# Pre-norm gated scan with top-two routed and shared expert MLP

A Trainium2 kernel in raw Bass, and a series of changes to it. Each change is traced through the code, then its result is given.

The kernel runs five hand-synchronised engine queues that meet only through semaphores. A first loop over NC groups of four tiles normalises `resid`, projects and scans it, adds the result back, normalises again into `z_all` and takes router logits. A second run of slots, each 256 rows, applies the expert MLP: SA shared slots, ROUTED slots on sorted rows, then SBN shared slots, with every fp32 operand split into a high and a low float32r part. Weights are loaded into `raw` and split into two `w_hi`/`w_lo` buffers that the ROUTED slots use alternately. In the last shared slots Pool gathers expert rows into `got`, Vector mixes them into `resid`, and SP stores finished tiles.

## The inputs

The reference program's inputs, by name, type and shape:

~~~text
L0_attn_x: float32 [4, 1024, 256]
L0_attn_w_qkva: float32 [768, 256]
L0_attn_gamma: float32 [256]
L0_ffn_router_w: float32 [7, 256]
L0_ffn_w_gate: float32 [7, 256, 1024]
L0_ffn_w_up: float32 [7, 256, 1024]
L0_ffn_w_down: float32 [7, 1024, 256]
L0_ffn_sw_gate: float32 [1, 256, 1024]
L0_ffn_sw_up: float32 [1, 256, 1024]
L0_ffn_sw_down: float32 [1, 1024, 256]
~~~

## The kernel

This version passes the check below. Parts that the changes do not touch are left out, as marked.

~~~python
from contextlib import ExitStack
import concourse.bass as bass
from concourse import mybir
F32 = mybir.dt.float32
F32R = mybir.dt.float32r
I32 = mybir.dt.int32
ALU = mybir.AluOpType
ACT = mybir.ActivationFunctionType
AX_X = mybir.AxisListType.X
P = 128
SLOT = 256
EPS = 1e-5
TINY2 = 1e-24
LOWEST = -3.0e38
def preln_scan_moe_kernel(nc, x, w_qkva, gamma, router_w, w_gate, w_up, w_down,
                          sw_gate, sw_up, sw_down, out):
    B, S, D = x.shape
    E, _, H = w_gate.shape
    N = B * S
    TILES = N // P
    BT = S // P
    CH = 512
    CT = CH // P
    KD = D // P
    JH = H // P
    EP = 8
    TOP = 2
    ST = SLOT // P
    SHARED = N // SLOT
    SA = SHARED // 2
    SBN = SHARED - SA
    ROUTED = (TOP * N + E * (SLOT - 1)) // SLOT
    ROUTED += ROUTED % 2
    THR = N // SLOT
    ZEROS = 4
    PAIRS = JH // 2
    WPART = KD * H
# ... lines 38 to 40 left out
    z_dram = nc.dram_tensor("z_rows", [N, D], F32).ap()
    sorted_dram = nc.dram_tensor("sorted_rows", [ROUTED * SLOT, D], F32).ap()
    y_dram = nc.dram_tensor("expert_rows", [ROUTED * SLOT, D], F32).ap()
    def rows_of(dram, slot):
        return dram.rearrange("(s t p) d -> s p t d", p=P, t=ST)[bass.ds(slot, 1)].rearrange(
            "a p t d -> p (a t) d")
    with ExitStack() as ctx:
        base = [(nc.sbuf_base + 31) // 32 * 32]
        def place(name, shape, dtype=F32, at=None):
            free = 4
            for n in shape[1:]:
                free *= n
            if at is None:
                at = base[0]
                base[0] += (free + 31) // 32 * 32
            return nc.alloc_sbuf_tensor_at(name, shape, dtype, offset=at), at
        def sb(name, shape, dtype=F32, at=None):
            return place(name, shape, dtype, at)[0]
        resid = sb("resid", [P, TILES, D])
# ... lines 60 to 90 left out
        GR = 8
# ... lines 92 to 114 left out
        DESC, SLOTS, THRS = iota_f[:, 0:EP], iota_f[0:1, EP:EP + ROUTED], iota_f[:, 48:48 + THR]
        assert EP + ROUTED <= 48 and THR <= 16
        logits = sb("logits", [P, TILES, EP])
        first = sb("first", [P, TOP, TILES, EP])
        tmp = sb("tmp", [P, TILES, EP])
        count = sb("count", [P, EP, TILES])
        keep = sb("keep", [P, EP, TILES])
        top = sb("top", [P, TOP, TILES])
        col = sb("col", [P, TILES])
        gap = sb("gap", [P, TILES])
        mix = sb("mix", [P, TOP, TILES])
        n_slots = sb("n_slots", [P, EP])
        s_incl = sb("s_incl", [P, EP])
        s_base = sb("s_base", [P, EP])
        pos_f = sb("pos_f", [P, TILES])
        pos = sb("pos", [P, TOP, TILES], I32)
        owner_f = sb("owner_f", [1, ROUTED])
        owner = sb("owner", [1, ROUTED], I32)
        assert base[0] <= nc.sbuf_usable_end, base[0]
        ps = ctx.enter_context(nc.psum_tensor("ps", [P, 8, 512], F32))
        def sem(name):
            return ctx.enter_context(nc.semaphore(name))
        NC = N // CH
        x_in = [sem(f"x_in{g}") for g in range(NC)]
        small_in = sem("small_in")
        raw_in = [sem(f"raw_in{k}") for k in range(3)]
        consts = sem("consts")
        pool_step = sem("pool_step")
# ... lines 143 to 177 left out
        x_split = sem("x_split")
        whi_ready = [sem(f"whi_ready{k}") for k in range(3)]
        wlo_ready = [sem(f"wlo_ready{k}") for k in range(3)]
        gu_psum = sem("gu_psum")
        silu_ready = sem("silu_ready")
        gated = sem("gated")
        hhi_ready = sem("hhi_ready")
        h_ready = sem("h_ready")
        down_psum = sem("down_psum")
        down_free = sem("down_free")
        y_out = [sem("y_out0"), sem("y_out1")]
        got_in = [sem(f"got_in{k}") for k in range(GR)]
        mixed = sem("mixed")
        outs = sem("outs")
        POOL_LO = (0, 2)
        NB0 = SA + ROUTED
        block = ctx.enter_context(nc.Block())
        def raw_rows(gate, up, down):
            return (gate.rearrange("(k p) h -> p k h", p=P), up.rearrange("(k p) h -> p k h", p=P),
                    down.rearrange("(j p) d -> p j d", p=P))
        raw_v = [raw[:, 0, :].rearrange("p (k h) -> p k h", k=KD),
                 raw[:, 1, :].rearrange("p (k h) -> p k h", k=KD),
                 raw[:, 2, :].rearrange("p (j d) -> p j d", j=JH)]
        @block.sync
        def _(sp):
            for g in range(NC):
                sp.dma_start(resid[:, g * CT:(g + 1) * CT, :], x_t[:, g * CT:(g + 1) * CT, :]
                             ).then_inc(x_in[g], 16)
                if g == 0:
                    sp.wait_ge(small_in, 48)
            def load_x(n, slot, dram, par, at):
                sp.wait_ge(xT_psum, n + 1)
                sp.dma_start(x_rows[:, par, :, :], rows_of(dram, slot)).then_inc(x_ld[par], 16)
            for k, src in enumerate(raw_rows(sw_gate[0], sw_up[0], sw_down[0])):
                sp.dma_start(raw_v[k], src).then_inc(raw_in[k], 16)
            z_v = z_dram.rearrange("(g k p) d -> g p k d", p=P, k=CT)
            def store_z(g):
                sp.wait_ge(z_ready, g + 1)
                sp.dma_start(z_v[g], z_all[:, g * CT:(g + 1) * CT, :]).then_inc(z_out[g], 16)
            sp.wait_ge(zeros_made, 1)
            rows = sorted_dram.rearrange("(z k p) d -> z p k d", p=P, z=ZEROS)
            for z in range(ZEROS):
                sp.dma_start(rows[z], zeros[:, :].unsqueeze(1).broadcast_to([P, rows.shape[2], D])
                             ).then_inc(zero_in, 16)
            for g in range(NC - 1):
                store_z(g)
                if g == 0:
                    sp.wait_ge(z_out[0], 16)
                    for u in range(2):
                        load_x(u, u, z_dram, u, 0)
            def load_w(sources, m):
                for k, src in enumerate(sources):
                    sp.wait_ge(wlo_ready[k], m)
                    sp.dma_start(raw_v[k], src).then_inc(raw_in[k], 16)
            def load_expert(r, m):
                e = sp.value_load(owner[0:1, bass.ds(r, 1)], min_val=0, max_val=E - 1)
                def of(w):
                    return w[bass.ds(e, 1)].rearrange("a r c -> (a r) c")
                load_w(raw_rows(of(w_gate), of(w_up), of(w_down)), m)
            store_z(NC - 1)
            for g in range(1, NC):
                sp.wait_ge(z_out[g], 16)
            for u in range(2):
                load_x(2 + u, 2 + u, z_dram, u, 0)
            sp.wait_ge(routed, 2)
            load_expert(0, 1)
            with sp.Fori(2, SA // 2) as i:
                for u in range(2):
                    load_x(i * 2 + u, i * 2 + u, z_dram, u, i)
            sp.wait_ge(scat, 16 * TOP * TILES)
            with sp.Fori(0, ROUTED // 2 - 1) as i:
                for u in range(2):
                    load_x(i * 2 + (SA + u), i * 2 + u, sorted_dram, u, i)
                    load_expert(i * 2 + (u + 1), i * 2 + (u + 2))
            load_x(NB0 - 2, ROUTED - 2, sorted_dram, 0, 0)
            load_expert(ROUTED - 1, ROUTED)
            load_x(NB0 - 1, ROUTED - 1, sorted_dram, 1, 0)
            load_w(raw_rows(sw_gate[0], sw_up[0], sw_down[0]), ROUTED + 1)
            for u in range(2):
                load_x(NB0 + u, SA + u, z_dram, u, 0)
            def store(i):
                sp.wait_ge(mixed, i * 2 * GR + 2 * GR)
                sp.wait_ge(down_free, i * 2 + (NB0 + 3))
                for half in range(2):
                    t0 = i * CT + half * (TILES // 2)
                    sp.dma_start(out_t[:, bass.ds(t0, CT), :], resid[:, bass.ds(t0, CT), :]
                                 ).then_inc(outs, 16)
            with sp.Fori(0, SBN // 2 - 1) as i:
                for u in range(2):
                    load_x(i * 2 + (NB0 + 2 + u), i * 2 + (SA + 2 + u), z_dram, u, i)
                store(i)
            store(SBN // 2 - 1)
            sp.wait_ge(outs, 16 * SBN)
            for u in range(2):
                sp.wait_ge(y_out[u], 16 + 16 * (ROUTED // 2))
            sp.wait_ge(zero_in, 16 * ZEROS)
        @block.gpsimd
        def _(pool):
            made = [0]
            def own(ins):
                made[0] += 1
                ins.then_inc(pool_step, 1)
            def step(ins):
                own(ins)
                pool.wait_ge(pool_step, made[0])
            own(pool.memset(ident[:, :], 0.0))
# ... lines 284 to 296 left out
            def inv_sqrt(out, a):
                step(pool.tensor_tensor(out, a, power[:, :], ALU.pow))
            def scales1(g):
                ts = slice(g * CT, (g + 1) * CT)
                pool.wait_ge(mv1_ready, g + 1)
                var, mean = mv1[:, ts, 1], mv1[:, ts, 0]
                step(pool.tensor_tensor(p_var[:, :], var, eps[:, :], ALU.add))
                inv_sqrt(p_rstd[:, :], p_var[:, :])
                step(pool.tensor_tensor(p_len[:, :], var, p_rstd[:, :], ALU.mult))
                step(pool.tensor_tensor(p_len[:, :], p_len[:, :], p_rstd[:, :], ALU.mult))
                step(pool.tensor_scalar(p_len[:, :], p_len[:, :], float(D), TINY2, ALU.mult, ALU.max))
                inv_sqrt(p_var[:, :], p_len[:, :])
                step(pool.tensor_tensor(p_var[:, :], p_var[:, :], p_rstd[:, :], ALU.mult))
                step(pool.tensor_scalar(scale1[:, ts], p_var[:, :], float(D) ** 0.5, None, ALU.mult))
                step(pool.tensor_tensor(p_len[:, :], mean, scale1[:, ts], ALU.mult))
                pool.tensor_scalar(bias1[:, ts], p_len[:, :], -1.0, None, ALU.mult
                                   ).then_inc(scaled1, 1)
                pool.wait_ge(scaled1, g + 1)
            def scales2(g):
                ts = slice(g * CT, (g + 1) * CT)
                pool.wait_ge(mv2_ready, g + 1)
                step(pool.tensor_tensor(p_var[:, :], mv2[:, ts, 1], eps[:, :], ALU.add))
                inv_sqrt(scale2[:, ts], p_var[:, :])
                step(pool.tensor_tensor(p_len[:, :], mv2[:, ts, 0], scale2[:, ts], ALU.mult))
                pool.tensor_scalar(bias2[:, ts], p_len[:, :], -1.0, None, ALU.mult
                                   ).then_inc(scaled2, 1)
                pool.wait_ge(scaled2, g + 1)
            def split_lo(k, m, buf):
                pool.wait_ge(whi_ready[k], m + 1)
                pool.tensor_tensor(w_lo[buf][:, k, :], raw[:, k, :], w_hi[buf][:, k, :].bitcast(F32),
                                   ALU.subtract).then_inc(wlo_ready[k], 1)
            pool.wait_ge(pool_step, made[0])
            for g in range(4):
                scales1(g)
            for g in range(NC):
                if g >= 1:
                    scales2(g - 1)
                if g + 4 < NC:
                    scales1(g + 4)
                if 4 <= g < 7:
                    split_lo(g - 4, 0, 0)
            scales2(NC - 1)
            pool.wait_ge(z_ready, NC)
            pool.wait_ge(zero_in, ZEROS * 16)
            pool.wait_ge(routed, 2)
            for t in range(TILES):
                for k in range(TOP):
                    pool.indirect_dma_start(
                        sorted_dram, bass.IndirectOffsetOnAxis(ap=pos[:, k, t:t + 1], axis=0),
                        z_all[:, t, :], None, bounds_check=ROUTED * SLOT - 1).then_inc(scat, 16)
            for k in POOL_LO:
                split_lo(k, 1, 1)
            with pool.Fori(0, ROUTED // 2) as i:
                for u in range(2):
                    for k in POOL_LO:
                        split_lo(k, i * 2 + (u + 2), u)
            for u in range(2):
                pool.wait_ge(y_out[u], 16 + 16 * (ROUTED // 2))
            for i in range(TILES // GR):
                for r in range(GR):
                    t = i * CT + r % CT + (r // CT) * (TILES // 2)
                    if i:
                        pool.wait_ge(mixed, TOP * ((i - 1) * GR + r + 1))
                    for k in range(TOP):
                        pool.indirect_dma_start(
                            got[:, r, k, :], None, y_dram,
                            bass.IndirectOffsetOnAxis(ap=pos[:, k, t:t + 1], axis=0),
                            bounds_check=ROUTED * SLOT - 1).then_inc(got_in[r], 16)
        @block.scalar
        def _(act):
            for k, (dst, src) in enumerate((
                    (w_nat[:, :, :], w_qkva.rearrange("(e p) d -> p e d", p=P)),
# ... lines 369 to 371 left out
            def h_rows(g):
                act.wait_ge(scaled1, g + 1)
                for t in range(g * CT, (g + 1) * CT):
                    last = act.activation(z_all[:, t, :], resid[:, t, :], ACT.Identity,
                                          scale=scale1[:, t:t + 1], bias=bias1[:, t:t + 1])
                last.then_inc(h_ready1, 1)
            act.wait_ge(consts, 3)
            act.activation(gT[:, :], ones[:, 0:KD], ACT.Sigmoid).then_inc(warm, 1)
            h_rows(0)
            act.wait_ge(prep, 1)
            act.wait_ge(warm, 1)
            act.activation(gT[:, :], ps[:, 6, 0:KD], ACT.Copy).then_inc(prep_done, 1)
            act.activation(rT[:, :, 0:E], ps[:, 7, 0:KD * E].rearrange("p (k e) -> p k e", k=KD),
                           ACT.Copy).then_inc(prep_done, 1)
            act.wait_ge(prep_done, 1)
            for k in range(KD):
                act.activation(wT_32[:, k, :].rearrange("p (a n) -> p a n", a=2),
                               ps[:, 2 * k:2 * k + 2, 0:3 * P], ACT.Copy,
                               scale=gT[:, k:k + 1]).then_inc(prep_done, 1)
            act.wait_ge(prep_done, 2 + KD)
            act.activation(wT_hi[:, :, :], wT_32[:, :, :], ACT.Copy).then_inc(prep_done, 1)
            def x_hi(n, par):
                act.wait_ge(xT_psum, n + 3)
                act.activation(xs_hi[:, par, :, :], ps[:, 6, :].rearrange("p (k n) -> p k n", k=KD),
                               ACT.Copy).then_inc(xhi_ready, 1)
            def z_rows(g):
                act.wait_ge(scaled2, g + 1)
                for t in range(g * CT, (g + 1) * CT):
                    last = act.activation(z_all[:, t, :], resid[:, t, :], ACT.Identity,
                                          scale=scale2[:, t:t + 1], bias=bias2[:, t:t + 1])
                last.then_inc(z_ready, 1)
            def h_hi_part(g):
                act.wait_ge(hT_psum, g + 1)
                if g >= 2:
                    act.wait_ge(q_psum, g - 1)
                act.activation(hT_hi[:, g % 2, :, :], ps[:, 0:2, :], ACT.Copy
                               ).then_inc(hT_rounded, 1)
            def zT_copy(g, bank):
                act.wait_ge(zT_psum, g + 1)
                if g >= 1:
                    act.wait_ge(lg_psum, g)
                act.activation(zT[g][:, :, :], ps[:, bank:bank + 2, :], ACT.Copy).then_inc(zT_ready, 1)
            h_hi_part(0)
            h_rows(1)
            for g in range(NC):
# ... lines 417 to 424 left out
                if g + 1 < NC:
                    h_hi_part(g + 1)
                else:
                    x_hi(0, 0)
                if g >= 1:
                    z_rows(g - 1)
                if g >= 2:
                    zT_copy(g - 2, 0)
                if 4 <= g < 7:
                    act.wait_ge(raw_in[g - 4], 16)
                    act.activation(w_hi[0][:, g - 4, :], raw[:, g - 4, :], ACT.Copy
                                   ).then_inc(whi_ready[g - 4], 1)
            zT_copy(NC - 2, 4)
            def slot(n, u, r=None, m=None, load=None, last=False, between=()):
                for p in range(PAIRS):
                    q = n * PAIRS + p
                    par = p % 2
                    act.wait_ge(gu_psum, q + 1)
                    act.activation(silu[:, par, :, :], ps[:, 2 * par:2 * par + 2, 0:SLOT], ACT.Silu
                                   ).then_inc(silu_ready, 1)
                    act.wait_ge(gated, q + 3)
                    if p == 0:
                        act.wait_ge(down_psum, n + 1)
                    act.activation(h_hi[:, 2 * p:2 * p + 2, :], h32[:, par, :, :], ACT.Copy
                                   ).then_inc(hhi_ready, 1)
                    if p in between:
                        between[p]()
                if not last:
                    x_hi(n + 1, 1 - u)
                if m is not None:
                    act.wait_ge(raw_in[2], load)
                    act.activation(w_hi[u][:, 2, :], raw[:, 2, :], ACT.Copy).then_inc(whi_ready[2], 1)
                if r is not None:
                    act.wait_ge(down_psum, n + 2)
                    act.wait_ge(y_out[u], r)
                    act.activation(y_rows[:, u, :, :], ps[:, 4:6, 0:D], ACT.Copy
                                   ).then_inc(down_free, 1)
                    act.wait_ge(down_free, n + 2)
                    act.dma_start(rows_of(y_dram, n - SA), y_rows[:, u, :, :]).then_inc(y_out[u], 16)
            slot(0, 0, between={0: lambda: z_rows(NC - 1), 2: lambda: zT_copy(NC - 1, 4)})
            slot(1, 1)
            act.wait_ge(gap_ready, 1)
            act.activation(mix[:, 0, :], gap[:, :], ACT.Sigmoid).then_inc(mix_ready, 1)
            act.activation(mix[:, 1, :], gap[:, :], ACT.Sigmoid, scale=-1.0).then_inc(mix_ready, 1)
            with act.Fori(1, SA // 2 - 1) as i:
                for u in range(2):
                    slot(i * 2 + u, u)
            slot(SA - 2, 0)
            act.wait_ge(scat, 16 * TOP * TILES)
            slot(SA - 1, 1, m=1, load=32)
            with act.Fori(0, ROUTED // 2) as i:
                for u in range(2):
                    slot(i * 2 + (SA + u), u, r=i * 16 + 16, m=i * 2 + (2 + u),
                         load=i * 32 + (48 + 16 * u))
            with act.Fori(0, SBN // 2 - 1) as i:
                for u in range(2):
                    slot(i * 2 + (NB0 + u), u)
            slot(NB0 + SBN - 2, 0)
            slot(NB0 + SBN - 1, 1, last=True)
        @block.tensor
        def _(pe):
            pe.wait_ge(consts, 3)
            pe.wait_ge(small_in, 48)
# ... lines 488 to 496 left out
            def turn(g, bank, signal):
                for kd in range(KD):
                    for k in range(CT):
                        last = pe.transpose(ps[:, bank + kd, k * P:(k + 1) * P],
                                            z_all[:, g * CT + k, kd * P:(kd + 1) * P], ident[:, :])
                last.then_inc(signal, 1)
            def turn_h(g):
                pe.wait_ge(h_ready1, g + 1)
                if g >= 1:
                    pe.wait_ge(hT_split, g)
                if g >= 4:
                    pe.wait_ge(lg_ready, g - 3)
                turn(g, 0, hT_psum)
            def turn_z(g, bank):
                pe.wait_ge(z_ready, g + 1)
                if g >= 1:
                    pe.wait_ge(lg_ready, g)
                turn(g, bank, zT_psum)
            def route(g, bank):
                pe.wait_ge(zT_ready, g + 1)
                if g >= 1:
                    pe.wait_ge(lg_ready, g)
                for k in range(CT):
                    for kd in range(KD):
                        last = pe.matmul(ps[:, bank, k * EP:k * EP + E],
                                         zT[g][:, kd, k * P:(k + 1) * P], rT[:, kd, 0:E],
                                         start=kd == 0, stop=kd == KD - 1)
                last.then_inc(lg_psum, 1)
            def project(g, part, bank, signal):
                c = g % 2
                for e in range(KD):
                    at = (part * KD + e) * P
                    terms = [(w, h, kd) for kd in range(KD)
                             for w, h in ((wT_hi, hT_hi), (wT_hi, hT_lo), (wT_lo, hT_hi))]
                    for i, (w, h, kd) in enumerate(terms):
                        last = pe.matmul(ps[:, bank + e, :], w[:, kd, at:at + P], h[:, c, kd, :],
                                         start=i == 0, stop=i == len(terms) - 1)
                last.then_inc(signal, 1)
            def turn_back(g, bank):
                pe.wait_ge(o_ready, g + 1)
                if g >= 1:
                    pe.wait_ge(res_ready, g)
                for k in range(CT):
                    for e in range(KD):
                        at = (k % 2) * D + e * P
                        last = pe.transpose(ps[:, bank + k // 2, at:at + P],
                                            y_sb[:, g % 2, e, k * P:(k + 1) * P], ident[:, :])
                last.then_inc(o_psum, 1)
            def turn_x(n, u, nth):
                pe.wait_ge(x_ld[u], nth)
                for t in range(ST):
                    for kd in range(KD):
                        last = pe.transpose(ps[:, 6, kd * SLOT + t * P:kd * SLOT + (t + 1) * P],
                                            x_rows[:, u, t, kd * P:(kd + 1) * P], ident[:, :])
                last.then_inc(xT_psum, 1)
# ... lines 552 to 581 left out
            def last_route():
                pe.wait_ge(res_ready, NC)
                route(NC - 2, 7)
            def last_turn():
                pe.wait_ge(zT_ready, NC - 1)
                turn_z(NC - 1, 4)
            def ranks():
                pe.wait_ge(hot, 1)
                flat = tmp[:, :, :].rearrange("p t e -> p (t e)")
                pe.matmul(ps[:, 7, 0:TILES * EP], below[:, :], flat, start=True, stop=True)
                pe.matmul(ps[:, 7, TILES * EP:2 * TILES * EP], ones[:, :], flat, start=True, stop=True
                          ).then_inc(pre_psum, 1)
            def slot(n, u, buf, nth, m=None, last_slot=False, between=()):
                pe.wait_ge(x_split, n + 1)
                if m is not None:
                    for k in range(2):
                        pe.wait_ge(wlo_ready[k], m + 1)
                hi, lo = w_hi[buf], w_lo[buf]
                for p in range(PAIRS):
                    q = n * PAIRS + p
                    pe.wait_ge(gated, q + 1)
                    for j in (2 * p, 2 * p + 1):
                        for part in range(2):
                            o = ps[:, 2 * (p % 2) + j % 2, part * SLOT:(part + 1) * SLOT]
                            at = [kd * H + j * P for kd in range(KD)]
                            terms = [(w, xx, kd) for kd in range(KD)
                                     for w, xx in ((hi, xs_hi), (hi, xs_lo), (lo, xs_hi))]
                            for i, (w, xx, kd) in enumerate(terms):
                                last = pe.matmul(o, w[:, part, at[kd]:at[kd] + P], xx[:, u, kd, :],
                                                 start=i == 0, stop=i == len(terms) - 1)
                    last.then_inc(gu_psum, 1)
                    if p in between:
                        between[p]()
                if not last_slot:
                    turn_x(n + 1, 1 - u, nth)
                if "down" in between:
                    between["down"]()
                if m is not None:
                    pe.wait_ge(wlo_ready[2], m + 1)
                pe.wait_ge(down_free, n + 1)
                for p in range(PAIRS):
                    pe.wait_ge(h_ready, n * PAIRS + (p + 3))
                    for j in (2 * p, 2 * p + 1):
                        for t in range(ST):
                            terms = ((h_hi, hi), (h_hi, lo), (h_lo, hi))
                            for i, (hh, w) in enumerate(terms):
                                last = pe.matmul(ps[:, 4 + t, 0:D], hh[:, j, t * P:(t + 1) * P],
                                                 w[:, 2, j * D:(j + 1) * D],
                                                 start=j == 0 and i == 0,
                                                 stop=j == JH - 1 and i == len(terms) - 1)
                last.then_inc(down_psum, 1)
            for k in range(3):
                pe.wait_ge(wlo_ready[k], 1)
            slot(0, 0, 0, 16, between={0: last_route, 2: last_turn, "down": lambda: route(NC - 1, 7)})
            slot(1, 1, 0, 32, between={0: ranks})
            with pe.Fori(1, SA // 2) as i:
                slot(i * 2, 0, 0, i * 16 + 16)
                slot(i * 2 + 1, 1, 0, i * 16 + 32)
            R0 = SA // 2
            with pe.Fori(0, ROUTED // 2) as i:
                slot(i * 2 + SA, 0, 1, i * 16 + 16 * (R0 + 1), m=i * 2 + 1)
                slot(i * 2 + (SA + 1), 1, 0, i * 16 + 16 * (R0 + 2), m=i * 2 + 2)
            B0 = NB0 // 2
            with pe.Fori(0, SBN // 2 - 1) as i:
                slot(i * 2 + NB0, 0, 1, i * 16 + 16 * (B0 + 1), m=ROUTED + 1)
                slot(i * 2 + (NB0 + 1), 1, 1, i * 16 + 16 * (B0 + 2))
            slot(NB0 + SBN - 2, 0, 1, 16 * (B0 + SBN // 2))
            slot(NB0 + SBN - 1, 1, 1, None, last_slot=True)
        @block.vector
        def _(dve):
            for s, n in ((xT_psum, 2), (gated, 2), (h_ready, 2), (down_psum, 1), (down_free, 1), (y_out[0], 16), (y_out[1], 16)):
                dve.sem_inc(s, n)
            made = [0]
            def step(ins):
                made[0] += 1
                ins.then_inc(dve_step, 1)
                dve.wait_ge(dve_step, made[0])
            dve.memset(zeros[:, :], 0.0).then_inc(zeros_made, 1)
# ... lines 660 to 662 left out
            def statistics(g, stats, mv, signal):
                if g >= 1:
                    dve.wait_ge(signal, g)
                for k in range(CT):
                    last = dve.bn_stats(stats[:, k, :], resid[:, g * CT + k, :])
                step(last)
                for k in range(CT):
                    last = dve.bn_aggr(mv[:, g * CT + k, :], stats[:, k, :])
                last.then_inc(signal, 1)
            def statistics1(g):
                dve.wait_ge(x_in[g], 16)
                statistics(g, stats1, mv1, mv1_ready)
            def h_lo_part(g):
                dve.wait_ge(hT_rounded, g + 1)
                dve.tensor_tensor(hT_lo[:, g % 2, :, :], ps[:, 0:2, :],
                                  hT_hi[:, g % 2, :, :].bitcast(F32), ALU.subtract
                                  ).then_inc(hT_split, 1)
            def residual(g, bank=6):
                dve.wait_ge(o_psum, g + 1)
                rows = resid[:, g * CT:(g + 1) * CT, :]
                dve.tensor_tensor(rows, ps[:, bank:bank + 2, :].rearrange("p b (k d) -> p (b k) d", d=D), rows,
                                  ALU.add).then_inc(res_ready, 1)
                dve.wait_ge(res_ready, g + 1)
                statistics(g, stats2, mv2, mv2_ready)
            def take_logits(g, bank):
                dve.wait_ge(lg_psum, g + 1)
                dve.tensor_copy(logits[:, g * CT:(g + 1) * CT, 0:E],
                                ps[:, bank, 0:CT * EP].rearrange("p (k e) -> p k e", e=EP)[:, :, 0:E]
                                ).then_inc(lg_ready, 1)
# ... lines 692 to 704 left out
            def times_q(g):
                c, q = g % 2, 2 + 2 * (g % 2)
                dve.wait_ge(q_psum, g + 1)
                dve.tensor_tensor(y_sb[:, c, :, :], ps[:, q:q + 2, :], y_sb[:, c, :, :], ALU.mult
                                  ).then_inc(o_ready, 1)
            def x_lo(n, par):
                dve.wait_ge(xhi_ready, n + 1)
                dve.tensor_tensor(xs_lo[:, par, :, :], ps[:, 6, :].rearrange("p (k n) -> p k n", k=KD),
                                  xs_hi[:, par, :, :].bitcast(F32), ALU.subtract).then_inc(x_split, 1)
            statistics1(0)
            statistics1(1)
            dve.wait_ge(prep_done, 3 + KD)
            dve.tensor_tensor(wT_lo[:, :, :], wT_32[:, :, :], wT_hi[:, :, :].bitcast(F32), ALU.subtract
                              ).then_inc(wT_split, 1)
            h_lo_part(0)
            dve.wait_ge(wT_split, 1)
            for g in range(2, 4):
                statistics1(g)
            for g in range(NC):
                if g >= 1:
                    residual(g - 1)
                if g >= 3:
                    take_logits(g - 3, 0)
                scan(g)
                if g + 1 < NC:
                    h_lo_part(g + 1)
                else:
                    x_lo(0, 0)
                times_q(g)
                if g + 4 < NC:
                    statistics1(g + 4)
            take_logits(NC - 3, 0)
            residual(NC - 1, 2)
            def over_experts(a):
                return a.unsqueeze(2).broadcast_to([P, TILES, EP])
            desc = DESC.unsqueeze(1).broadcast_to([P, TILES, EP])
            def choose(k):
                if k == 0:
                    dve.wait_ge(lg_ready, NC)
                    dve.wait_ge(consts, 3)
                step(dve.tensor_reduce(top[:, k, :], logits[:, :, :], AX_X, ALU.max))
                step(dve.tensor_tensor(tmp[:, :, :], logits[:, :, :], over_experts(top[:, k, :]),
                                       ALU.is_equal))
                step(dve.tensor_tensor(tmp[:, :, :], tmp[:, :, :], desc, ALU.mult))
                step(dve.tensor_reduce(col[:, :], tmp[:, :, :], AX_X, ALU.max))
                step(dve.tensor_tensor(first[:, k, :, :], over_experts(col[:, :]), desc, ALU.is_equal))
# ... lines 751 to 759 left out
            def rank():
# ... lines 761 to 778 left out
                step(dve.tensor_tensor(tmp[:, :, :], before, count[:, :, :].rearrange("p e t -> p t e"),
                                       ALU.add))
                for k in range(TOP):
                    step(dve.tensor_tensor(first[:, k, :, :], first[:, k, :, :], tmp[:, :, :], ALU.mult))
                    step(dve.tensor_reduce(pos_f[:, :], first[:, k, :, :], AX_X, ALU.add))
                    ins = dve.tensor_copy(pos[:, k, :], pos_f[:, :])
                    if k < TOP - 1:
                        step(ins)
                ins.then_inc(routed, 1)
                dve.tensor_tensor(owner_c[:, :, :], s_incl[0:1, 0:E].unsqueeze(1).broadcast_to([1, ROUTED, E]),
                                  SLOTS.unsqueeze(2).broadcast_to([1, ROUTED, E]), ALU.is_le
                                  ).then_inc(dve_step, 1)
                made[0] += 1
                dve.wait_ge(dve_step, made[0])
                step(dve.tensor_reduce(owner_f[:, :], owner_c[:, :, :], AX_X, ALU.add))
                step(dve.tensor_scalar(owner_f[:, :], owner_f[:, :], float(E - 1), None, ALU.min))
                dve.tensor_copy(owner[:, :], owner_f[:, :]).then_inc(routed, 1)
            def mix_tile(r, k, t, n_mixed, n_got):
                if k == 0:
                    dve.wait_ge(got_in[r], n_got)
                else:
                    dve.wait_ge(mixed, n_mixed)
                row = resid[:, bass.ds(t, 1), :]
                dve.scalar_tensor_tensor(out=row, in0=got[:, r, k:k + 1, :],
                                         scalar=mix[:, k, bass.ds(t, 1)], in1=row,
                                         op0=ALU.mult, op1=ALU.add).then_inc(mixed, 1)
            def split_hi(k, m, buf, load):
                dve.wait_ge(raw_in[k], load)
                dve.tensor_copy(w_hi[buf][:, k, :], raw[:, k, :]).then_inc(whi_ready[k], 1)
            def split_lo(k, m, buf, half):
                cols = slice(half * WPART // 2, (half + 1) * WPART // 2)
                dve.wait_ge(whi_ready[k], m + 1)
                ins = dve.tensor_tensor(w_lo[buf][:, k, cols], raw[:, k, cols],
                                        w_hi[buf][:, k, cols].bitcast(F32), ALU.subtract)
                if half:
                    ins.then_inc(wlo_ready[k], 1)
            def slot(n, u, m=None, load=None, shared=None, back=None, last=False, between=()):
                for p in range(PAIRS):
                    q = n * PAIRS + p
                    par = p % 2
                    dve.wait_ge(silu_ready, q + 1)
                    dve.wait_ge(h_ready, q + 1)
                    dve.tensor_tensor(h32[:, par, :, :], ps[:, 2 * par:2 * par + 2, SLOT:2 * SLOT],
                                      silu[:, par, :, :], ALU.mult).then_inc(gated, 1)
                    if m is not None and p < 2:
                        dve.wait_ge(gu_psum, n * PAIRS)
                        split_hi(p, m, u, load)
                    if back is not None:
                        r = u * CT + p
                        t = back * CT + (p + u * (TILES // 2))
                        done = back * (TOP * GR) + (TOP * r + 1)
                        mix_tile(r, 0, t, None, back * (16 * TOP) + 16 * TOP)
                    if m is not None and p >= 2:
                        split_lo(1, m, u, p - 2)
                    dve.wait_ge(hhi_ready, q + 1)
                    dve.tensor_tensor(h_lo[:, 2 * p:2 * p + 2, :], h32[:, par, :, :],
                                      h_hi[:, 2 * p:2 * p + 2, :].bitcast(F32), ALU.subtract
                                      ).then_inc(h_ready, 1)
                    if back is not None:
                        mix_tile(r, 1, t, done, None)
                    if p in between:
                        between[p]()
                if not last:
                    x_lo(n + 1, 1 - u)
                if "down" in between:
                    between["down"]()
                if shared is not None:
                    dve.wait_ge(down_psum, n + 2)
                    if back is not None:
                        dve.wait_ge(mixed, back * (TOP * GR) + TOP * CT * (u + 1))
                    rows = resid[:, bass.ds(shared, ST), :]
                    dve.tensor_tensor(rows, ps[:, 4:6, 0:D], rows, ALU.add).then_inc(down_free, 1)
                    dve.wait_ge(down_free, n + 2)
            def choices():
                take_logits(NC - 1, 7)
                for k in range(TOP):
                    choose(k)
            slot(0, 0, shared=0, between={0: lambda: take_logits(NC - 2, 7), "down": choices})
            slot(1, 1, shared=ST, between={"down": rank})
            with dve.Fori(1, SA // 2 - 1) as i:
                for u in range(2):
                    slot(i * 2 + u, u, shared=i * (2 * ST) + u * ST)
            slot(SA - 2, 0, shared=(SA - 2) * ST)
            dve.wait_ge(scat, 16 * TOP * TILES)
            slot(SA - 1, 1, m=1, load=32, shared=(SA - 1) * ST)
            with dve.Fori(0, ROUTED // 2) as i:
                for u in range(2):
                    slot(i * 2 + (SA + u), u, m=i * 2 + (2 + u), load=i * 32 + (48 + 16 * u))
            dve.wait_ge(mix_ready, TOP)
            with dve.Fori(0, SBN // 2 - 1) as i:
                for u in range(2):
# ... lines 870 to 873 left out
_INS = ['L0_attn_x', 'L0_attn_w_qkva', 'L0_attn_gamma', 'L0_ffn_router_w', 'L0_ffn_w_gate',
        'L0_ffn_w_up', 'L0_ffn_w_down', 'L0_ffn_sw_gate', 'L0_ffn_sw_up', 'L0_ffn_sw_down']
def kernel(**inputs):
# ... lines 877 to 882 left out
    for name in _INS:
        a = _np.ascontiguousarray(inputs[name])
        arrays[f"in_{name}_dram"] = a
        args.append(nc.dram_tensor(f"in_{name}_dram", a.shape, _mybir.dt.from_np(a.dtype), kind="ExternalInput").ap())
    shape = inputs['L0_attn_x'].shape
    args.append(nc.dram_tensor("out_0_dram", shape, _mybir.dt.float32, kind="ExternalOutput").ap())
# ... lines 889 to 892 left out
~~~

## The check

Each version is built for the chip and then run in the instruction-level simulator with its race detector on. The run must end, and the outputs must be finite and agree with the reference within bounds. A version can fail by a data race (a PSUM bank conflict among them), a semaphore race, a deadlock, NaN or inf, wrong values, a read of memory that it has not written, or a refusal by the build. The simulator fills memory that was never written with NaN and refuses most reads of bytes that still belong to an earlier tile.

## Change 1, to the kernel above

~~~diff
--- before.py
+++ after.py
@@ -435,7 +435,7 @@
                     act.activation(w_hi[0][:, g - 4, :], raw[:, g - 4, :], ACT.Copy
                                    ).then_inc(whi_ready[g - 4], 1)
             zT_copy(NC - 2, 4)
-            def slot(n, u, r=None, m=None, load=None, last=False, between=()):
+            def slot(n, u, r=None, last=False, between=()):
                 for p in range(PAIRS):
                     q = n * PAIRS + p
                     par = p % 2
@@ -451,9 +451,6 @@
                         between[p]()
                 if not last:
                     x_hi(n + 1, 1 - u)
-                if m is not None:
-                    act.wait_ge(raw_in[2], load)
-                    act.activation(w_hi[u][:, 2, :], raw[:, 2, :], ACT.Copy).then_inc(whi_ready[2], 1)
                 if r is not None:
                     act.wait_ge(down_psum, n + 2)
                     act.wait_ge(y_out[u], r)
@@ -466,16 +463,12 @@
             act.wait_ge(gap_ready, 1)
             act.activation(mix[:, 0, :], gap[:, :], ACT.Sigmoid).then_inc(mix_ready, 1)
             act.activation(mix[:, 1, :], gap[:, :], ACT.Sigmoid, scale=-1.0).then_inc(mix_ready, 1)
-            with act.Fori(1, SA // 2 - 1) as i:
+            with act.Fori(1, SA // 2) as i:
                 for u in range(2):
                     slot(i * 2 + u, u)
-            slot(SA - 2, 0)
-            act.wait_ge(scat, 16 * TOP * TILES)
-            slot(SA - 1, 1, m=1, load=32)
             with act.Fori(0, ROUTED // 2) as i:
                 for u in range(2):
-                    slot(i * 2 + (SA + u), u, r=i * 16 + 16, m=i * 2 + (2 + u),
-                         load=i * 32 + (48 + 16 * u))
+                    slot(i * 2 + (SA + u), u, r=i * 16 + 16)
             with act.Fori(0, SBN // 2 - 1) as i:
                 for u in range(2):
                     slot(i * 2 + (NB0 + u), u)
@@ -642,8 +635,10 @@
                 slot(i * 2 + SA, 0, 1, i * 16 + 16 * (R0 + 1), m=i * 2 + 1)
                 slot(i * 2 + (SA + 1), 1, 0, i * 16 + 16 * (R0 + 2), m=i * 2 + 2)
             B0 = NB0 // 2
+            for k in range(3):
+                pe.wait_ge(wlo_ready[k], ROUTED + 2)
             with pe.Fori(0, SBN // 2 - 1) as i:
-                slot(i * 2 + NB0, 0, 1, i * 16 + 16 * (B0 + 1), m=ROUTED + 1)
+                slot(i * 2 + NB0, 0, 1, i * 16 + 16 * (B0 + 1))
                 slot(i * 2 + (NB0 + 1), 1, 1, i * 16 + 16 * (B0 + 2))
             slot(NB0 + SBN - 2, 0, 1, 16 * (B0 + SBN // 2))
             slot(NB0 + SBN - 1, 1, 1, None, last_slot=True)
@@ -718,8 +713,7 @@
                               ).then_inc(wT_split, 1)
             h_lo_part(0)
             dve.wait_ge(wT_split, 1)
-            for g in range(2, 4):
-                statistics1(g)
+            statistics1(2)
             for g in range(NC):
                 if g >= 1:
                     residual(g - 1)
@@ -731,8 +725,8 @@
                 else:
                     x_lo(0, 0)
                 times_q(g)
-                if g + 4 < NC:
-                    statistics1(g + 4)
+                if g + 3 < NC:
+                    statistics1(g + 3)
             take_logits(NC - 3, 0)
             residual(NC - 1, 2)
             def over_experts(a):
@@ -805,13 +799,10 @@
             def split_hi(k, m, buf, load):
                 dve.wait_ge(raw_in[k], load)
                 dve.tensor_copy(w_hi[buf][:, k, :], raw[:, k, :]).then_inc(whi_ready[k], 1)
-            def split_lo(k, m, buf, half):
-                cols = slice(half * WPART // 2, (half + 1) * WPART // 2)
+            def split_lo(k, m, buf):
                 dve.wait_ge(whi_ready[k], m + 1)
-                ins = dve.tensor_tensor(w_lo[buf][:, k, cols], raw[:, k, cols],
-                                        w_hi[buf][:, k, cols].bitcast(F32), ALU.subtract)
-                if half:
-                    ins.then_inc(wlo_ready[k], 1)
+                dve.tensor_tensor(w_lo[buf][:, k, :], raw[:, k, :], w_hi[buf][:, k, :].bitcast(F32),
+                                  ALU.subtract).then_inc(wlo_ready[k], 1)
             def slot(n, u, m=None, load=None, shared=None, back=None, last=False, between=()):
                 for p in range(PAIRS):
                     q = n * PAIRS + p
@@ -820,16 +811,17 @@
                     dve.wait_ge(h_ready, q + 1)
                     dve.tensor_tensor(h32[:, par, :, :], ps[:, 2 * par:2 * par + 2, SLOT:2 * SLOT],
                                       silu[:, par, :, :], ALU.mult).then_inc(gated, 1)
-                    if m is not None and p < 2:
-                        dve.wait_ge(gu_psum, n * PAIRS)
+                    if m is not None and p < 3:
+                        if p < 2:
+                            dve.wait_ge(gu_psum, n * PAIRS)
+                        else:
+                            dve.wait_ge(down_psum, n + 1)
                         split_hi(p, m, u, load)
                     if back is not None:
                         r = u * CT + p
                         t = back * CT + (p + u * (TILES // 2))
                         done = back * (TOP * GR) + (TOP * r + 1)
                         mix_tile(r, 0, t, None, back * (16 * TOP) + 16 * TOP)
-                    if m is not None and p >= 2:
-                        split_lo(1, m, u, p - 2)
                     dve.wait_ge(hhi_ready, q + 1)
                     dve.tensor_tensor(h_lo[:, 2 * p:2 * p + 2, :], h32[:, par, :, :],
                                       h_hi[:, 2 * p:2 * p + 2, :].bitcast(F32), ALU.subtract
@@ -838,6 +830,8 @@
                         mix_tile(r, 1, t, done, None)
                     if p in between:
                         between[p]()
+                if m is not None:
+                    split_lo(1, m, u)
                 if not last:
                     x_lo(n + 1, 1 - u)
                 if "down" in between:
~~~

The change moves the rounding of weight part 2 from the Scalar engine to the Vector engine's `split_hi`, makes `split_lo` one instruction, hoists the tensor engine's last `wlo_ready` waits, and runs `statistics1` three groups ahead. Two things are to be checked: whether Pool's `scales1`, still four groups ahead, always gets `mv1_ready` without a cycle of waits, and whether `w_hi[u][:, 2, :]` is overwritten only after its last `down_psum` reader.

`statistics1` covers groups 0 to 2 before Vector's loop and group g+3 at the end of trip g, so Pool's `scales1(g + 4)` waits for the end of Vector's trip g+1. For `h_lo_part(g + 2)` that trip needs `h_hi_part(g + 2)`, which Scalar has behind `h_rows(g + 3)`, hence `scaled1` of g+4. Scalar has `z_rows(g - 1)` ahead of `h_hi_part(g + 2)`, hence `scaled2` of g. Pool posts these in `scales1(g + 3)`, one trip earlier or before the loop, and in `scales2(g - 1)`, just before the wait. `scales1(3)` waits on trip 0, which needs `scaled1` of 3, posted by `scales1(2)`. No circle closes.

`down_psum` starts at 1, and PE slot n-1 raises it to n+1 on its last down matmul. The Trainium skill (TensorE: Matmul & The Clock Gate) states that matmuls complete in program order. Vector's branch for p of 2 waits for n+1 before `split_hi` writes buffer u. Slot SA-1 reads buffer 0, SA buffer 1, SA+1 buffer 0, so from slot SA on the buffer refilled in slot n was last read in slot n-1, and the overwrite follows that read. Slot SA-1 makes the first write to buffer 1, behind the `scat` wait that Vector keeps.

Verdict: it passes the check.

Result: the version passed the check.

## Change 2, on top of change 1

~~~diff
--- before.py
+++ after.py
@@ -255,19 +255,21 @@
             load_w(raw_rows(sw_gate[0], sw_up[0], sw_down[0]), ROUTED + 1)
             for u in range(2):
                 load_x(NB0 + u, SA + u, z_dram, u, 0)
-            def store(i):
-                sp.wait_ge(mixed, i * 2 * GR + 2 * GR)
-                sp.wait_ge(down_free, i * 2 + (NB0 + 3))
+            def store(j):
+                sp.wait_ge(mixed, j * (2 * TOP * ST) + 2 * TOP * ST)
                 for half in range(2):
-                    t0 = i * CT + half * (TILES // 2)
-                    sp.dma_start(out_t[:, bass.ds(t0, CT), :], resid[:, bass.ds(t0, CT), :]
+                    if half:
+                        sp.wait_ge(down_free, j + (NB0 + 2))
+                    t0 = j * ST + half * (TILES // 2)
+                    sp.dma_start(out_t[:, bass.ds(t0, ST), :], resid[:, bass.ds(t0, ST), :]
                                  ).then_inc(outs, 16)
             with sp.Fori(0, SBN // 2 - 1) as i:
                 for u in range(2):
                     load_x(i * 2 + (NB0 + 2 + u), i * 2 + (SA + 2 + u), z_dram, u, i)
-                store(i)
-            store(SBN // 2 - 1)
-            sp.wait_ge(outs, 16 * SBN)
+                    store(i * 2 + u)
+            for u in range(2):
+                store(SBN - 2 + u)
+            sp.wait_ge(outs, 2 * 16 * SBN)
             for u in range(2):
                 sp.wait_ge(y_out[u], 16 + 16 * (ROUTED // 2))
             sp.wait_ge(zero_in, 16 * ZEROS)
@@ -326,13 +328,13 @@
                 pool.tensor_tensor(w_lo[buf][:, k, :], raw[:, k, :], w_hi[buf][:, k, :].bitcast(F32),
                                    ALU.subtract).then_inc(wlo_ready[k], 1)
             pool.wait_ge(pool_step, made[0])
-            for g in range(4):
+            for g in range(3):
                 scales1(g)
             for g in range(NC):
                 if g >= 1:
                     scales2(g - 1)
-                if g + 4 < NC:
-                    scales1(g + 4)
+                if g + 3 < NC:
+                    scales1(g + 3)
                 if 4 <= g < 7:
                     split_lo(g - 4, 0, 0)
             scales2(NC - 1)
~~~

The change makes `store(j)` send `ST` tiles from each half of `resid` for each of the last SBN shared slots, doubles the final `outs` count, and runs Pool's `scales1` three groups ahead. Two things are to be checked: whether the `mixed` count awaited in `store(j)` means that the tiles it sends from both halves are mixed, and whether Pool's new order of `scales1` and `scales2` leaves no cycle of waits.

`mix_tile` keeps `r = u * CT + p` and `t = back * CT + (p + u * (TILES // 2))`. A slot with u = 0 mixes r = 0 to 3, four tiles of the first half; the slot with u = 1 mixes r = 4 to 7, four tiles of the second half. Each tile gives two increments. `store(0)` waits for `mixed` of 8, which is reached by first-half tiles alone. Its second copy also waits for `down_free` of NB0+2: one starting credit plus slots 0 to NB0. It then reads tiles TILES//2 and TILES//2+1, which are r = 4 and 5.

Those tiles get their first mixing by increments 9 and 11, in slot NB0+1. There `mix_tile` waits for `got_in[r]` at k = 0 and for `mixed` at k = 1. The `scalar_tensor_tensor` write for r = 4 and SP's read of the same `resid` row are unordered, and a chip could send the row without its expert terms.

Pool's `scales1(g + 3)` waits for Vector's trip g, which needs `scaled1` of g+3 and `scaled2` of g-1, both posted in earlier Pool trips or before the loop. The race on `resid` decides.

Verdict: it fails with a data race.

Result: the version failed with a data race.

~~~text
RaceCondition: Single-core race (core 0)
WRITE(resid_49) without proper synchronization with prior op READ(resid_49) that updates outs to 32, but this WRITE only waited on outs >= 0. The prior op is SDMA packets on HWDGE queue of SP (qSPDynamicHW) engines 0,1,2,3,4,5,6,7,8,9,10,11,12,13,14,15 (#190 on engine 0).
Prior Instruction I-378 :  SP DMACopy out=[dt.float32@out_0_dram_set:R[SP_tmp_370][[256, 128], [32768, 2], [1, 256]], R64[SP_bcreg1_lo:SP_bcreg1_hi]] in=[dt.float32@resid_49_set:R[SP_tmp_376][[8192, 128], [256, 2], [1, 256]], R64[SP_bcreg1_lo:SP_bcreg1_hi]] queue=qSPDynamicHW mode=Copy oob_is_err=True cce_op=AluOpType.bypass single_packet=False ant_dge_precooked=True  update:S[outs]+=16
[cut]
~~~

## Change 3, to the kernel above

~~~diff
--- before.py
+++ after.py
@@ -122,7 +122,7 @@
         top = sb("top", [P, TOP, TILES])
         col = sb("col", [P, TILES])
         gap = sb("gap", [P, TILES])
-        mix = sb("mix", [P, TOP, TILES])
+        mix_w = sb("mix_w", [P, TOP, TILES])
         n_slots = sb("n_slots", [P, EP])
         s_incl = sb("s_incl", [P, EP])
         s_base = sb("s_base", [P, EP])
@@ -191,6 +191,8 @@
         outs = sem("outs")
         POOL_LO = (0, 2)
         NB0 = SA + ROUTED
+        def place_of(j, p):
+            return j * ST + (p % ST + p // ST * (TILES // 2))
         block = ctx.enter_context(nc.Block())
         def raw_rows(gate, up, down):
             return (gate.rearrange("(k p) h -> p k h", p=P), up.rearrange("(k p) h -> p k h", p=P),
@@ -255,12 +257,13 @@
             load_w(raw_rows(sw_gate[0], sw_up[0], sw_down[0]), ROUTED + 1)
             for u in range(2):
                 load_x(NB0 + u, SA + u, z_dram, u, 0)
-            def store(i):
-                sp.wait_ge(mixed, i * 2 * GR + 2 * GR)
-                sp.wait_ge(down_free, i * 2 + (NB0 + 3))
+            def store(j):
+                sp.wait_ge(mixed, j * (2 * TOP * ST) + 2 * TOP * ST)
                 for half in range(2):
-                    t0 = i * CT + half * (TILES // 2)
-                    sp.dma_start(out_t[:, bass.ds(t0, CT), :], resid[:, bass.ds(t0, CT), :]
+                    if half:
+                        sp.wait_ge(down_free, j + (NB0 + 2))
+                    t0 = j * ST + half * (TILES // 2)
+                    sp.dma_start(out_t[:, bass.ds(t0, ST), :], resid[:, bass.ds(t0, ST), :]
                                  ).then_inc(outs, 16)
             with sp.Fori(0, SBN // 2 - 1) as i:
                 for u in range(2):
@@ -354,9 +357,10 @@
                 pool.wait_ge(y_out[u], 16 + 16 * (ROUTED // 2))
             for i in range(TILES // GR):
                 for r in range(GR):
-                    t = i * CT + r % CT + (r // CT) * (TILES // 2)
+                    t = place_of(i * 2 + r // (2 * ST), r % (2 * ST))
                     if i:
-                        pool.wait_ge(mixed, TOP * ((i - 1) * GR + r + 1))
+                        j = (i - 1) * 2 + r // (2 * ST)
+                        pool.wait_ge(mixed, 2 * TOP * ST * j + 2 * ST + r % (2 * ST) + 1)
                     for k in range(TOP):
                         pool.indirect_dma_start(
                             got[:, r, k, :], None, y_dram,
@@ -464,8 +468,8 @@
             slot(0, 0, between={0: lambda: z_rows(NC - 1), 2: lambda: zT_copy(NC - 1, 4)})
             slot(1, 1)
             act.wait_ge(gap_ready, 1)
-            act.activation(mix[:, 0, :], gap[:, :], ACT.Sigmoid).then_inc(mix_ready, 1)
-            act.activation(mix[:, 1, :], gap[:, :], ACT.Sigmoid, scale=-1.0).then_inc(mix_ready, 1)
+            act.activation(mix_w[:, 0, :], gap[:, :], ACT.Sigmoid).then_inc(mix_ready, 1)
+            act.activation(mix_w[:, 1, :], gap[:, :], ACT.Sigmoid, scale=-1.0).then_inc(mix_ready, 1)
             with act.Fori(1, SA // 2 - 1) as i:
                 for u in range(2):
                     slot(i * 2 + u, u)
@@ -793,15 +797,19 @@
                 step(dve.tensor_reduce(owner_f[:, :], owner_c[:, :, :], AX_X, ALU.add))
                 step(dve.tensor_scalar(owner_f[:, :], owner_f[:, :], float(E - 1), None, ALU.min))
                 dve.tensor_copy(owner[:, :], owner_f[:, :]).then_inc(routed, 1)
-            def mix_tile(r, k, t, n_mixed, n_got):
-                if k == 0:
-                    dve.wait_ge(got_in[r], n_got)
-                else:
-                    dve.wait_ge(mixed, n_mixed)
-                row = resid[:, bass.ds(t, 1), :]
-                dve.scalar_tensor_tensor(out=row, in0=got[:, r, k:k + 1, :],
-                                         scalar=mix[:, k, bass.ds(t, 1)], in1=row,
-                                         op0=ALU.mult, op1=ALU.add).then_inc(mixed, 1)
+            def mix(j, u, nth):
+                for k in range(TOP):
+                    for p in range(2 * ST):
+                        r = u * 2 * ST + p
+                        if k == 0:
+                            dve.wait_ge(got_in[r], nth)
+                        else:
+                            dve.wait_ge(mixed, j * (2 * TOP * ST) + (p + 1))
+                        t = place_of(j, p)
+                        row = resid[:, bass.ds(t, 1), :]
+                        dve.scalar_tensor_tensor(out=row, in0=got[:, r, k:k + 1, :],
+                                                 scalar=mix_w[:, k, bass.ds(t, 1)], in1=row,
+                                                 op0=ALU.mult, op1=ALU.add).then_inc(mixed, 1)
             def split_hi(k, m, buf, load):
                 dve.wait_ge(raw_in[k], load)
                 dve.tensor_copy(w_hi[buf][:, k, :], raw[:, k, :]).then_inc(whi_ready[k], 1)
@@ -823,29 +831,24 @@
                     if m is not None and p < 2:
                         dve.wait_ge(gu_psum, n * PAIRS)
                         split_hi(p, m, u, load)
-                    if back is not None:
-                        r = u * CT + p
-                        t = back * CT + (p + u * (TILES // 2))
-                        done = back * (TOP * GR) + (TOP * r + 1)
-                        mix_tile(r, 0, t, None, back * (16 * TOP) + 16 * TOP)
                     if m is not None and p >= 2:
                         split_lo(1, m, u, p - 2)
                     dve.wait_ge(hhi_ready, q + 1)
                     dve.tensor_tensor(h_lo[:, 2 * p:2 * p + 2, :], h32[:, par, :, :],
                                       h_hi[:, 2 * p:2 * p + 2, :].bitcast(F32), ALU.subtract
                                       ).then_inc(h_ready, 1)
-                    if back is not None:
-                        mix_tile(r, 1, t, done, None)
                     if p in between:
                         between[p]()
                 if not last:
                     x_lo(n + 1, 1 - u)
                 if "down" in between:
                     between["down"]()
+                if back is not None:
+                    mix(back * 2 + u, u, back * (16 * TOP) + 16 * TOP)
                 if shared is not None:
                     dve.wait_ge(down_psum, n + 2)
                     if back is not None:
-                        dve.wait_ge(mixed, back * (TOP * GR) + TOP * CT * (u + 1))
+                        dve.wait_ge(mixed, back * (4 * TOP * ST) + 2 * TOP * ST * (u + 1))
                     rows = resid[:, bass.ds(shared, ST), :]
                     dve.tensor_tensor(rows, ps[:, 4:6, 0:D], rows, ALU.add).then_inc(down_free, 1)
                     dve.wait_ge(down_free, n + 2)
~~~

The change gathers the mixing into one `mix` call per slot over tiles given by `place_of`, renames the weights `mix_w`, and rewrites the body of `store` to send `ST` tiles per half. Two things are to be checked: whether Pool's `mixed` wait covers the last read of `got[:, r]` before its refill, and whether the calls of `store` and the final `outs` wait cover every tile of `out`.

`mix(j, u, nth)` walks p = 0 to 3 with k = 0, then again with k = 1, and each instruction raises `mixed`. Slot j owns increments 8j+1 to 8j+8, and the entry with p = `r % (2 * ST)` is read last by increment 8j+5+p. Before a refill Pool waits for `2 * TOP * ST * j + 2 * ST + r % (2 * ST) + 1`, which is also 8j+5+p, with j the slot that last used entry r. The refill follows the last read.

`store(j)` now sets `t0 = j * ST + half * (TILES // 2)` and sends two tiles from each half. It is called as `store(i)` once per trip of `sp.Fori(0, SBN // 2 - 1)` and as `store(SBN // 2 - 1)`: SBN/2 calls, 2·SBN tiles. SHARED is TILES/2 and SBN is half of SHARED, so TILES is 4·SBN. Only the first SBN tiles of each half, which is 2·SBN long, are sent.

The calls make SBN copies of 16, so `sp.wait_ge(outs, 16 * SBN)` passes and the run ends. Half of `out` stays unwritten and holds the simulator's NaN.

Verdict: it produces NaN or inf.

Result: the version produced NaN or inf.

~~~text
output 0 (4, 1024, 256): relative error nan (under 2e-2 is asked for); farthest at (1, 0, 0): nan for -0.2182217836380005; 524288 of 1048576 elements are not finite
~~~

## Change 4, to the kernel above

~~~diff
--- before.py
+++ after.py
@@ -122,7 +122,7 @@
         top = sb("top", [P, TOP, TILES])
         col = sb("col", [P, TILES])
         gap = sb("gap", [P, TILES])
-        mix = sb("mix", [P, TOP, TILES])
+        mix_w = sb("mix_w", [P, TOP, TILES])
         n_slots = sb("n_slots", [P, EP])
         s_incl = sb("s_incl", [P, EP])
         s_base = sb("s_base", [P, EP])
@@ -191,6 +191,8 @@
         outs = sem("outs")
         POOL_LO = (0, 2)
         NB0 = SA + ROUTED
+        def place_of(j, p):
+            return j * ST + (p % ST + p // ST * (TILES // 2))
         block = ctx.enter_context(nc.Block())
         def raw_rows(gate, up, down):
             return (gate.rearrange("(k p) h -> p k h", p=P), up.rearrange("(k p) h -> p k h", p=P),
@@ -354,9 +356,10 @@
                 pool.wait_ge(y_out[u], 16 + 16 * (ROUTED // 2))
             for i in range(TILES // GR):
                 for r in range(GR):
-                    t = i * CT + r % CT + (r // CT) * (TILES // 2)
+                    t = place_of(i * 2 + r // (2 * ST), r % (2 * ST))
                     if i:
-                        pool.wait_ge(mixed, TOP * ((i - 1) * GR + r + 1))
+                        j = (i - 1) * 2 + r // (2 * ST)
+                        pool.wait_ge(mixed, 2 * TOP * ST * j + 2 * ST + r % (2 * ST) + 1)
                     for k in range(TOP):
                         pool.indirect_dma_start(
                             got[:, r, k, :], None, y_dram,
@@ -464,8 +467,8 @@
             slot(0, 0, between={0: lambda: z_rows(NC - 1), 2: lambda: zT_copy(NC - 1, 4)})
             slot(1, 1)
             act.wait_ge(gap_ready, 1)
-            act.activation(mix[:, 0, :], gap[:, :], ACT.Sigmoid).then_inc(mix_ready, 1)
-            act.activation(mix[:, 1, :], gap[:, :], ACT.Sigmoid, scale=-1.0).then_inc(mix_ready, 1)
+            act.activation(mix_w[:, 0, :], gap[:, :], ACT.Sigmoid).then_inc(mix_ready, 1)
+            act.activation(mix_w[:, 1, :], gap[:, :], ACT.Sigmoid, scale=-1.0).then_inc(mix_ready, 1)
             with act.Fori(1, SA // 2 - 1) as i:
                 for u in range(2):
                     slot(i * 2 + u, u)
@@ -793,15 +796,19 @@
                 step(dve.tensor_reduce(owner_f[:, :], owner_c[:, :, :], AX_X, ALU.add))
                 step(dve.tensor_scalar(owner_f[:, :], owner_f[:, :], float(E - 1), None, ALU.min))
                 dve.tensor_copy(owner[:, :], owner_f[:, :]).then_inc(routed, 1)
-            def mix_tile(r, k, t, n_mixed, n_got):
-                if k == 0:
-                    dve.wait_ge(got_in[r], n_got)
-                else:
-                    dve.wait_ge(mixed, n_mixed)
-                row = resid[:, bass.ds(t, 1), :]
-                dve.scalar_tensor_tensor(out=row, in0=got[:, r, k:k + 1, :],
-                                         scalar=mix[:, k, bass.ds(t, 1)], in1=row,
-                                         op0=ALU.mult, op1=ALU.add).then_inc(mixed, 1)
+            def mix(j, u, nth):
+                for k in range(TOP):
+                    for p in range(2 * ST):
+                        r = u * 2 * ST + p
+                        if k == 0:
+                            dve.wait_ge(got_in[r], nth)
+                        else:
+                            dve.wait_ge(mixed, j * (2 * TOP * ST) + (p + 1))
+                        t = place_of(j, p)
+                        row = resid[:, bass.ds(t, 1), :]
+                        dve.scalar_tensor_tensor(out=row, in0=got[:, r, k:k + 1, :],
+                                                 scalar=mix_w[:, k, bass.ds(t, 1)], in1=row,
+                                                 op0=ALU.mult, op1=ALU.add).then_inc(mixed, 1)
             def split_hi(k, m, buf, load):
                 dve.wait_ge(raw_in[k], load)
                 dve.tensor_copy(w_hi[buf][:, k, :], raw[:, k, :]).then_inc(whi_ready[k], 1)
@@ -823,29 +830,24 @@
                     if m is not None and p < 2:
                         dve.wait_ge(gu_psum, n * PAIRS)
                         split_hi(p, m, u, load)
-                    if back is not None:
-                        r = u * CT + p
-                        t = back * CT + (p + u * (TILES // 2))
-                        done = back * (TOP * GR) + (TOP * r + 1)
-                        mix_tile(r, 0, t, None, back * (16 * TOP) + 16 * TOP)
                     if m is not None and p >= 2:
                         split_lo(1, m, u, p - 2)
                     dve.wait_ge(hhi_ready, q + 1)
                     dve.tensor_tensor(h_lo[:, 2 * p:2 * p + 2, :], h32[:, par, :, :],
                                       h_hi[:, 2 * p:2 * p + 2, :].bitcast(F32), ALU.subtract
                                       ).then_inc(h_ready, 1)
-                    if back is not None:
-                        mix_tile(r, 1, t, done, None)
                     if p in between:
                         between[p]()
                 if not last:
                     x_lo(n + 1, 1 - u)
                 if "down" in between:
                     between["down"]()
+                if back is not None:
+                    mix(back * 2 + u, u, back * (16 * TOP) + 16 * TOP)
                 if shared is not None:
                     dve.wait_ge(down_psum, n + 2)
                     if back is not None:
-                        dve.wait_ge(mixed, back * (TOP * GR) + TOP * CT * (u + 1))
+                        dve.wait_ge(mixed, back * (4 * TOP * ST) + 2 * TOP * ST * (u + 1))
                     rows = resid[:, bass.ds(shared, ST), :]
                     dve.tensor_tensor(rows, ps[:, 4:6, 0:D], rows, ALU.add).then_inc(down_free, 1)
                     dve.wait_ge(down_free, n + 2)
~~~

The change replaces the interleaved `mix_tile` calls with one `mix` call late in each slot, assigns tiles through `place_of`, and renames the weights `mix_w`. Two things are to be checked: whether Pool's new `mixed` threshold is reached only after both reads that free `got[:, r]`, and whether the unchanged `store(i)` waits cover every tile it sends under the new order of mixing.

Pool fills entry r with tile `place_of(i * 2 + r // (2 * ST), r % (2 * ST))`, and slot j = 2i+u reads entry r = 4u+p as `place_of(j, p)`, the same tile. In `mix` the k = 0 pass makes increments 8j+1 to 8j+4 and the k = 1 pass 8j+5 to 8j+8. The Trainium skill (PSUM — Partial Sum Buffer) calls the Vector queue strict FIFO, so a count of 8j+5+p follows both reads of the entry. Pool's threshold is 8j+4+p+1, the same number, for the slot that used the entry one trip before.

`store(i)` sends four tiles from 4i in each half. Slot j mixes tiles 2j and 2j+1 of each half, so slots 2i and 2i+1 mix exactly these eight and end at 16i+16, which is `i * 2 * GR + 2 * GR`. `load_x` gives slot NB0+j the z rows of slot SA+j, tiles 2j and 2j+1 of the second half. `down_free` of 2i+NB0+3 is one starting credit plus slots 0 to NB0+2i+1, so those shared adds are done too. First-half adds belong to slots 0 to SA-1.

Verdict: it passes the check.

Result: the version passed the check.

## Change 5, on top of change 4

~~~diff
--- before.py
+++ after.py
@@ -257,19 +257,21 @@
             load_w(raw_rows(sw_gate[0], sw_up[0], sw_down[0]), ROUTED + 1)
             for u in range(2):
                 load_x(NB0 + u, SA + u, z_dram, u, 0)
-            def store(i):
-                sp.wait_ge(mixed, i * 2 * GR + 2 * GR)
-                sp.wait_ge(down_free, i * 2 + (NB0 + 3))
+            def store(j):
+                sp.wait_ge(mixed, j * (2 * TOP * ST) + 2 * TOP * ST)
                 for half in range(2):
-                    t0 = i * CT + half * (TILES // 2)
-                    sp.dma_start(out_t[:, bass.ds(t0, CT), :], resid[:, bass.ds(t0, CT), :]
+                    if half:
+                        sp.wait_ge(down_free, j + (NB0 + 2))
+                    t0 = j * ST + half * (TILES // 2)
+                    sp.dma_start(out_t[:, bass.ds(t0, ST), :], resid[:, bass.ds(t0, ST), :]
                                  ).then_inc(outs, 16)
             with sp.Fori(0, SBN // 2 - 1) as i:
                 for u in range(2):
                     load_x(i * 2 + (NB0 + 2 + u), i * 2 + (SA + 2 + u), z_dram, u, i)
-                store(i)
-            store(SBN // 2 - 1)
-            sp.wait_ge(outs, 16 * SBN)
+                    store(i * 2 + u)
+            for u in range(2):
+                store(SBN - 2 + u)
+            sp.wait_ge(outs, 2 * 16 * SBN)
             for u in range(2):
                 sp.wait_ge(y_out[u], 16 + 16 * (ROUTED // 2))
             sp.wait_ge(zero_in, 16 * ZEROS)
~~~

The change makes `store(j)` send `ST` tiles from each half of `resid` after each of the last SBN shared slots, interleaves those stores with `load_x`, and doubles the final `outs` count. Two things are to be checked: whether the `mixed` and `down_free` waits follow the last write to each tile sent, and whether no `load_x` placed behind a `store` is needed for that store's waits to be met.

Slot j mixes `place_of(j, p)` for p = 0 to 3, tiles 2j and 2j+1 of both halves, with increments 8j+1 to 8j+8. `store(j)` waits for 8j+8 and copies these same four tiles. First-half tiles had their shared add in slots 0 to SA-1, so the mixing is their last write. In the second half the add of slot NB0+j comes after Vector's own `mixed` wait and raises `down_free`, which started at 1, to NB0+j+2. The second copy waits for exactly `j + (NB0 + 2)`, so both copies follow the last write.

SP loads slots NB0 and NB0+1 before the loop; trip i then runs the load of NB0+2+2i, `store(2i)`, the load of NB0+3+2i and `store(2i+1)`. When `store(j)` in the loop waits, rows through NB0+j+2 are requested. Slot NB0+j needs rows only through NB0+j+1, for `turn_x(n + 1, 1 - u, nth)` and `x_lo(n + 1, 1 - u)`. The two stores behind the loop have every load before them, so no store waits on a load behind it. SBN calls of two copies give `2 * 16 * SBN`.

Verdict: it passes the check.

Result: the version passed the check.
